# A change to a kernel

A Trainium2 kernel in Tile. Each change is traced through the code before it is run; then its result is given, and at the end why.

## The inputs

The reference program's inputs, by name, type and shape:

~~~text
x: float32 [1250, 1024]
src: int32 [20000]
dst: int32 [20000]
L0_gnn_ln_in_g: float32 [1024]
L0_gnn_ln_in_b: float32 [1024]
L0_gnn_W1: float32 [1024, 512]
L0_gnn_b1: float32 [512]
L0_gnn_W2: float32 [512, 256]
L0_gnn_b2: float32 [256]
L0_gnn_layer_Wa: float32 [3, 256, 256]
L0_gnn_layer_ba: float32 [3, 256]
L0_gnn_layer_Wb: float32 [3, 256, 256]
L0_gnn_layer_bb: float32 [3, 256]
L0_gnn_layer_ng: float32 [3, 256]
L0_gnn_layer_nb: float32 [3, 256]
L0_gnn_Wd1: float32 [256, 512]
L0_gnn_bd1: float32 [512]
L0_gnn_Wd2: float32 [512, 1024]
L0_gnn_bd2: float32 [1024]
L0_gnn_out_g: float32 [1024]
L0_gnn_out_b: float32 [1024]
L1_gnn_W_self0: float32 [1024, 1024]
L1_gnn_W_neigh0: float32 [1024, 1024]
L1_gnn_b0: float32 [1024]
L1_gnn_W_self1: float32 [1024, 1024]
L1_gnn_W_neigh1: float32 [1024, 1024]
L1_gnn_b1: float32 [1024]
~~~

## The kernel

This version passes the check below. Parts that the changes do not touch are left out, as marked.

~~~python
from contextlib import ExitStack
import numpy as np
import concourse.bass as bass
import concourse.tile as tile
from concourse import mybir
from concourse.masks import make_identity
from concourse._compat import with_exitstack
F32 = mybir.dt.float32
F32R = mybir.dt.float32r
BF16 = mybir.dt.bfloat16
F16 = mybir.dt.float16
I32 = mybir.dt.int32
AF = mybir.ActivationFunctionType
ALU = mybir.AluOpType
AX = mybir.AxisListType
PSUM = bass.MemoryType.PSUM
DRAM = bass.MemoryType.DRAM
P = 128
N = 1250
NG = 4
NN = N + NG
NT = 10
D = 1024
DH = 512
DB = 256
E = 20000
ET = (E + P - 1) // P
CAP = 4095
GT = 5
NGR = (ET + GT - 1) // GT
WIN = [(0, 16), (5, 21), (11, 31), (19, 39), (25, 51)]
GW, GWL = 50, 21
WMAX = 26
AW = NN + 16
CH = [(0, 418), (418, 418), (836, 418)]
NH = 5
NP = NT * P
HD = D // 2
CL = [(0, 384), (384, 512), (896, 358)]
CL_T = [(0, 3), (3, 7), (7, 10)]
PCH = [(0, 1), (2, 3), (4, 5), (6, 7), (8, 9)]
PW = 256
EPS = 1e-5
C_G, C_B, C_B1, C_BA, C_BD1 = 0, 8, 16, 20, 26
NVEC = 30
def gz(t):
    return P if t < NT - 1 else N - (NT - 1) * P + NG
def rz(t):
    return P if t < NT - 1 else N - (NT - 1) * P
@with_exitstack
def tile_gnn(ctx, tc, x, es, vecs, W1, W2, b2, Wa, Wb, bb, ng, nb, Wd1, Wd2, bd2, og, ob,
             Ws0, Wn0, b0l, Ws1, Wn1, b1l, out):
    nc = tc.nc
    V, S, G, T = nc.vector, nc.scalar, nc.gpsimd, nc.tensor
    dram = ctx.enter_context(tc.tile_pool(name="dram", bufs=1, space=DRAM))
    const = ctx.enter_context(tc.tile_pool(name="const", bufs=1))
    small = ctx.enter_context(tc.tile_pool(name="small", bufs=5))
    ring = ctx.enter_context(tc.tile_pool(name="ring", bufs=3))
    psp = tc.alloc_tile_pool(name="ps", bufs=4, space=PSUM, reuse_waits="tile")
    A_d = dram.tile([P, NT, NN], F32, name="A_d")
    A_g = dram.tile([P, NT, NN], F32, name="A_g")
    xg_d = dram.tile([NG, D], F32, name="xg_d")
    x1_d = dram.tile([NT, P, D], F32, name="x1_d")
    h1_d = dram.tile([NT, P, D], F32, name="h1_d")
    def bcast(ap, n):
        return bass.AP(tensor=ap.tensor, offset=ap.offset, ap=[[0, P], [1, n]])
    vec = const.tile([P, NVEC], F32, name="vec")
    ident = const.tile([P, P], F32, name="ident")
    epsc = const.tile([P, 1], F32, name="epsc")
    ones = const.tile([P, P], F32, name="ones")
    onesr = const.tile([2, P], F32R, name="onesr")
    def stats_to_rstd(mv, n):
        sd = small.tile([P, 1], F32, name="sd")
        S.activation(sd[:n], mv[:n, 1:2], AF.Sqrt, bias=epsc[:n])
        rs = small.tile([P, 1], F32, name="rs")
        V.reciprocal(rs[:n], sd[:n])
        return rs
    def bnstats(src, n, width):
        k = (width + 511) // 512
        st = small.tile([P, 2, 6], F32, name="st")
        for i in range(k):
            V.bn_stats(st[:n, i, :], src[:n, i * 512:min(width, i * 512 + 512)])
        mv = small.tile([P, 2], F32, name="mv")
        V.bn_aggr(mv[:n], st[:n, :k, :])
        return mv
    def mm3(ps, a_hi, a_lo, b_hi, b_lo, start, stop):
        T.matmul(ps, a_hi, b_hi, start=start, stop=False)
        T.matmul(ps, a_hi, b_lo, start=False, stop=False)
        T.matmul(ps, a_lo, b_hi, start=False, stop=stop)
    def pst(name, tag="ps", dt=F32):
        return psp.tile([P, 512], dt, name=name, tag=tag)
    def wraw():
        return ring.tile([P, 512], F32, name="wraw")
    def split_w(raw, hi, lo, eng=V):
        S.activation(hi, raw, AF.Copy)
        return eng.tensor_sub(lo, raw, hi.bitcast(F32))
    def inv_std(vs, n):
        sd = small.tile([P, 1], F32, name="sd")
        S.activation(sd[:n], vs[:n, 0:1], AF.Sqrt, bias=epsc[:n], scale=1.0 / D)
        rs = small.tile([P, 1], F32, name="rs")
        V.reciprocal(rs[:n], sd[:n])
        return rs
    def row_stats(src, n, s1, junk):
        nm = small.tile([P, 1], F32, name="nmm")
        V.tensor_scalar(nm[:n], s1[:n], -1.0 / D, None, ALU.mult)
        vs = small.tile([P, 1], F32, name="vs")
        S.activation(junk[:n], src[:n], AF.Square, bias=nm[:n], accum_out=vs[:n])
        return nm, inv_std(vs, n)
    def normalize(t_, n, nm, rs):
        nb_ = small.tile([P, 1], F32, name="nb_")
        V.tensor_mul(nb_[:n], nm[:n], rs[:n])
        S.activation(t_[:n], t_[:n], AF.Identity, bias=nb_[:n], scale=rs[:n])
    def relu_split(ps, w, bias, hi, lo, pool, width, act, eng=V):
        y = pool.tile([P, width], F32, name="ysp", tag="ysp", bufs=2)
        S.activation(y[:, :w], ps[:, :w], AF.Relu, bias=bias)
        if act:
            S.activation(hi, y[:, :w], AF.Copy)
        else:
            V.tensor_copy(hi, y[:, :w])
        eng.tensor_sub(lo, y[:, :w], hi.bitcast(F32))
    def load_x_rows(dst, t):
        n = rz(t)
        nc.sync.dma_start(dst[:n], x[t * P:t * P + n])
        if n < P:
            nc.sync.dma_start(dst[n:n + NG], xg_d)
    Ap = tc.alloc_tile_pool(name="A1", bufs=1, reuse_waits="tile")
    S1 = tc.alloc_tile_pool(name="S1", bufs=1, reuse_waits="tile")
    epsc0 = S1.tile([P, 1], F32, name="epsc0")
    est = S1.tile([P, 2 * NGR * GT + 3 * (NGR + 1) + 3 * GT], I32, name="est")
# ... lines 130 to 138 left out
    def fetch_x(t):
        xs[t] = S1.tile([P, D], F32, name=f"xs{t}", tag="xs", bufs=4)
        load_x_rows(xs[t], t)
# ... lines 142 to 144 left out
    zr = S1.tile([NP - NN, 64], F32, name="zr")
    G.memset(zr, 0.0)
    for dst in (xg_d, x1_d[NT - 1, gz(NT - 1):], h1_d[NT - 1, gz(NT - 1):]):
        k = dst.shape[0]
        nc.sync.dma_start(dst.rearrange("g (k c) -> g k c", c=64), zr[:k].unsqueeze(1).broadcast_to([k, D // 64, 64]))
# ... lines 150 to 153 left out
    def bn(t):
        st = small.tile([P, 2, 6], F32, name="st")
        for i in range(2):
            V.bn_stats(st[:, i], xs[t][:, i * 512:i * 512 + 512])
        return st
    def bn_mv(st, t):
        mv = small.tile([P, 2], F32, name="mv")
        V.bn_aggr(mv, st)
        return mv
    def bn_std(mv):
        sd = small.tile([P, 1], F32, name="sd")
        S.activation(sd, mv[:, 1:2], AF.Sqrt, bias=epsc)
        return mv, sd
    def bn_norm(t, mv, sd, cols=((0, D),)):
        rs = small.tile([P, 1], F32, name="rs")
        V.reciprocal(rs, sd)
        for lo, hi in cols:
            V.tensor_scalar(xs[t][:, lo:hi], xs[t][:, lo:hi], mv[:, 0:1], rs, ALU.subtract, ALU.mult)
            yield
    def warm_up(n):
        pw = pst("pw")
        for _ in range(n):
            T.matmul(pw[:, :256], iq[:, :P], iq[:, :256], start=True, stop=True)
    WA, WB = 0, 8
    order = {mybir.EngineType.DVE, mybir.EngineType.Activation, mybir.EngineType.Pool, mybir.EngineType.PE}
    with tc.high_priority(), tc.manual_schedule(engines=order):
        V.memset(epsc, EPS)
        S.activation(epsc0, epsc, AF.Sqrt)
        V.memset(ones, 1.0)
        iq = S1.tile([P, NT * WMAX], F16, name="iq")
        G.iota(iq, pattern=[[1, NT * WMAX]], base=1, channel_multiplier=0, allow_small_or_imprecise_dtypes=True)
        ir = S1.tile([P, P], BF16, name="ir")
        G.iota(ir, pattern=[[1, P]], base=0, channel_multiplier=0, allow_small_or_imprecise_dtypes=True)
        make_identity(nc, ident)
        dd, dn, blk = (S1.tile([P, NGR, GT], I32, name=nm_) for nm_ in ("dd", "dn", "blk"))
        va, vn = (S1.tile([P, NGR, GT], F32, name=nm_) for nm_ in ("va", "vn"))
        rp = S1.tile([P, NGR * GT, 2], BF16, name="rp")
        qp = S1.tile([P, NGR * GT, 2], F16, name="qp")
        q4 = S1.tile([P, NGR], F32, name="q4")
        vcnt = S1.tile([P, 1], F32, name="vcnt")
        anci = S1.tile([1, NGR + 1], I32, name="anci")
        ac, ad = (S1.tile([1, NGR + 1], F32, name=nm_) for nm_ in ("ac", "ad"))
        acnt = S1.tile([1, 2], F32, name="acnt")
# ... lines 197 to 206 left out
        V.scalar_tensor_tensor(va, vn, 1.0, va, ALU.mult, ALU.mult, accum_out=vcnt)
# ... lines 208 to 213 left out
        flf = S1.tile([1, 1], F32, name="flf")
        V.tensor_scalar(flf, pc[:1, 0:1], E + 2 * NGR + 0.5, None, ALU.is_lt)
        fli = S1.tile([1, 1], I32, name="fli")
        V.tensor_copy(fli, flf)
        warm_up(WB)
    def pairs(ap):
        return ap.unsqueeze(len(ap.shape)).broadcast_to(list(ap.shape) + [2])
# ... lines 221 to 233 left out
    cb = S1.tile([P, NGR], F32, name="cb")
    carry = {}
    def ln_x(t):
# ... lines 237 to 244 left out
        junk = S1.tile([P, D], BF16, name="junk", tag="junk", bufs=1)
        s1 = small.tile([P, 1], F32, name="s1")
# ... lines 247 to 249 left out
    pa = {}
    onehot = {}
    LOOK = 1
    def one_hots(g):
        k = min(GT, ET - g * GT)
        R = S1.tile([P, GT, P], BF16, name="R", tag="R", bufs=LOOK + 2)
# ... lines 256 to 258 left out
        Q = []
        for j in range(0, k, 2):
            n = min(2, k - j)
            m = NT * (WIN[j][1] - WIN[j][0])
            q = S1.tile([P, n, m], BF16, name=f"Q{j}", tag=f"Q{j}", bufs=LOOK + 2)
# ... lines 264 to 272 left out
    def edge_tile(e):
        g, j = divmod(e, GT)
        R, Q = onehot[g]
# ... lines 276 to 285 left out
        if g < NGR - 1:
            carry[g] = S1.tile([P, NT, 1], F32, name="carry", tag="carry", bufs=4)
# ... lines 288 to 292 left out
    def ahead(g):
        nonlocal n_oh
        while n_oh < min(NGR, g):
            one_hots(n_oh)
            n_oh += 1
    def some_edges(k):
        nonlocal n_ed
        for _ in range(k):
            ahead(n_ed // GT + LOOK + 1)
            if n_ed < ET:
                edge_tile(n_ed)
                n_ed += 1
    flag = nc.values_load(fli[0:1, 0:1], min_val=0, max_val=1)
    bases = []
    for g0, g1, top in ((1, NGR - 1, AW - GW), (NGR - 1, NGR, AW - GWL)):
        on = [nc.values_load_multi_w_load_instructions(
            anci[0:1, g0:g1], engines=[eng], min_val=0, max_val=top,
            skip_runtime_bounds_check_because="the bases are node numbers, limited above before the load")[1]
            for eng in (mybir.EngineType.Activation, mybir.EngineType.Pool)]
        bases += zip(*on)
    with tc.If(flag > 0):
        acc = Ap.tile([P, NT, AW], F32, name="acc", tag="A")
        V.memset(acc, 0.0)
        general_adjacency(tc, psp, acc[:, :, :N], (esrc, est[:, ne:2 * ne]), ident, ones, x, A_g, xg_d)
        A = Ap.tile([P, NT, AW], F32R, name="A", tag="A")
        nc.sync.dma_start(A.bitcast(F32)[:, :, :NN], A_g)
    hpool = tc.alloc_tile_pool(name="H", bufs=1, side="right", reuse_waits="tile")
    hf = [hpool.tile([P, 5, DB], F32, name=f"hf{i}") for i in range(2)]
    def new_h(i):
        return [[hpool.tile([P, 5, DB], F32R, name=f"h{i}{s}{j}", tag=f"h{s}{j}", bufs=2) for j in range(2)]
                for s in "hl"]
    B1 = tc.alloc_tile_pool(name="B1", bufs=1, side="right", reuse_waits="tile")
    W1h = B1.tile([P, 8, DH], F32R, name="w1h")
    W1l = B1.tile([P, 8, DH], F32R, name="w1l")
    b1c = const.tile([P, 4], F32, name="b1c")
    def fetch_W1(k):
        if k not in raws:
            if k < 7:
                raws[k] = B1.tile([P, DH], F32, name=f"w1r{k}", tag="yh" if k % 2 else "yl", bufs=2)
            else:
                raws[k] = wraw()
            nc.sync.dma_start(raws[k], W1[k * P:(k + 1) * P])
    def split_W1(k):
        raw = raws[k]
        split_w(raw, W1h[:, k], W1l[:, k], G)
    h0 = {}
    def new_h0(c):
        return [B1.tile([P, 8, PW + 2], F32R, name=f"h0{s}{c}", tag=f"h0{s}", bufs=2) for s in "hl"]
    def transpose_x(c, ks=(0, 2, 4, 6)):
        tiles = PCH[c]
        w = sum(gz(t) for t in tiles)
        if c not in h0:
            h0[c] = new_h0(c)
# ... lines 346 to 358 left out
    b2c = S1.tile([P, DB], F32, name="b2c")
    W2h, W2l = (hpool.tile([P, 4, DB], F32R, name=f"w2{s}", tag=f"h{s}0", bufs=2) for s in "hl")
    def load_W2():
        for i in range(2):
            raw = wraw().rearrange("p (k f) -> p k f", k=2)
            nc.sync.dma_start(raw, W2[i * 256:(i + 1) * 256].rearrange("(k p) f -> p k f", p=P))
            split_w(raw, W2h[:, 2 * i:2 * i + 2], W2l[:, 2 * i:2 * i + 2], G)
    yt = {}
    def y_chunk(c, f, per):
        w = sum(gz(t) for t in PCH[c])
        if f % 2 == 0:
            yt[c, f // 2] = (B1.tile([P, 2, PW], F32R, name="yh", tag="yh", bufs=2),
                             B1.tile([P, 2, PW], F32R, name="yl", tag="yl", bufs=2))
# ... lines 372 to 374 left out
        else:
            ps = pst("ps_y")
            fs = slice(f * P, f * P + P)
            for k in range(8):
                mm3(ps[:, :w], W1h[:, k, fs], W1l[:, k, fs], h0[c][0][:, k, :w], h0[c][1][:, k, :w],
                    k == 0, k == 7)
                some_edges((k + 1) * per // 8 - k * per // 8)
        relu_split(ps, w, b1c[:, f:f + 1], yh[:, f % 2, :w], yl[:, f % 2, :w], S1, PW, f % 2 == 0, V)
    hh, hl = new_h("i")
    def h_rows(t):
        n = gz(t)
        o = (t % 2) * P
        ps = pst("ps_h")
        for k in range(4):
            yh, yl = yt[t // 2, k // 2]
            mm3(ps[:n, :DB], yh[:, k % 2, o:o + n], yl[:, k % 2, o:o + n], W2h[:, k], W2l[:, k], k == 0, k == 3)
        i, j = t // 5, t % 5
        V.tensor_add(hf[i][:n, j], ps[:n, :DB], b2c[:n])
        S.activation(hh[i][:n, j], hf[i][:n, j], AF.Copy)
        G.tensor_sub(hl[i][:n, j], hf[i][:n, j], hh[i][:n, j].bitcast(F32))
    for k in range(3, 7):
        fetch_W1(k)
# ... lines 397 to 400 left out
    HEAD = 256
    with tc.manual_schedule(engines=order):
        std0 = bn_std(bn_mv(st0, 0))
        split_W1(0)
        std1 = bn_std(bn_mv(bn(1), 1))
        parts = [bn_norm(t, *std, ((0, HEAD), (HEAD, D))) for t, std in enumerate((std0, std1))]
        for part in 2 * parts:
            next(part)
        mv2 = bn_mv(bn(2), 2)
# ... lines 410 to 425 left out
        for k in range(8):
            for f in range(4):
                fs = slice(f * P, f * P + P)
                mm3(first[f][:, :PW + 2], W1h[:, k, fs], W1l[:, k, fs], h0[0][0][:, k], h0[0][1][:, k],
                    k == 0, k == 7)
            if k == 0:
# ... lines 432 to 452 left out
    NC = len(PCH)
    SLOTS = 13
# ... lines 455 to 476 left out
    WD2 = tc.alloc_tile_pool(name="WD2", bufs=1, reuse_waits="tile")
    asum = WD2.tile([P, NN], F32, name="asum", tag="wd2_3")
    C3 = tc.alloc_tile_pool(name="C3", bufs=1, reuse_waits="tile")
    bd2c, obc = (C3.tile([P, D], F32, name=nm_) for nm_ in ("bd2c", "obc"))
    B2 = tc.alloc_tile_pool(name="B2", bufs=1, side="right", reuse_waits="tile")
    identr = B2.tile([P, P], F32R, name="identr")
    V.tensor_copy(identr, ident)
    dg_d = dram.tile([P, NN], F32, name="dg_d")
    def degrees():
        for c0, w in CL:
            ps = pst("ps_d")
            T.matmul(ps[:, :w], ones, asum[:, c0:c0 + w], start=True, stop=True)
            V.tensor_scalar(asum[:, c0:c0 + w], ps[:, :w], -1.0, 1.0, ALU.add, ALU.max)
            nc.sync.dma_start(dg_d[:, c0:c0 + w], asum[:, c0:c0 + w])
    L = {}
    loads = {}
    def load_wab(i, eng=G):
        wh, wl = (B2.tile([P, 4, DB], F32R, name=f"wab{s}{i}", tag=f"w{i % 2}{s}") for s in "hl")
        for j, src in enumerate((Wa, Wb)):
            raw = wraw().rearrange("p (k f) -> p k f", k=2)
            nc.sync.dma_start(raw, src[i].rearrange("(k p) f -> p k f", p=P))
            split = split_w(raw, wh[:, 2 * j:2 * j + 2], wl[:, 2 * j:2 * j + 2], eng)
            loads["wab"] = split
        L[i] = dict(ps={}, w=(wh, wl))
    def begin_layer(i):
        ngc, nbc = (B2.tile([P, DB], F32, name=nm_, tag=nm_, bufs=1) for nm_ in ("ngc", "nbc"))
        bbr = wraw()[0:1, :DB]
        bbl = wraw()[0:1, :DB]
        bbc = B2.tile([2, DB], F32R, name="bbc", bufs=1)
        nc.sync.dma_start(bbr, bass.AP(tensor=bb.tensor, offset=bb.offset + i * DB, ap=[[DB, 1], [1, DB]]))
        split_w(bbr, bbc[0:1], bbl)
        nc.sync.dma_start(bbc[1:2].bitcast(F32), bbl)
        nc.sync.dma_start(ngc, bcast(ng[i], DB))
        loads["nb"] = nc.sync.dma_start(nbc, bcast(nb[i], DB))
        z = new_z(("zh", "zl")) + new_z(("z1h", "z1l")) if i else z_first + new_z(("z1h", "z1l"))
        L[i].update(vecs=(bbc, ngc, nbc), z=z)
    def new_z(names):
        return [[B2.tile([P, NN], F32R, name=f"{nm_}{k}", tag=f"{nm_}{k}") for k in range(2)] for nm_ in names]
    def agg(i, c, t0, t1, fs=(0, 1)):
        c0, w = CL[c]
        for f in fs:
            if t0 == 0:
                L[i]["ps"][c, f] = pst("ps_z", "pa")
            ps = L[i]["ps"][c, f]
            for t in range(t0, t1):
                n = gz(t)
                for s, hx in enumerate((hh, hl)):
                    T.matmul(ps[:, :w], hx[t // 5][:n, t % 5, f * P:(f + 1) * P], A[:n, t, c0:c0 + w],
                             start=(t == 0 and s == 0), stop=(t == NT - 1 and s == 1))
            if t1 == NT:
                zh, zl = L[i]["z"][:2]
                cs = slice(c0, c0 + w)
                S.activation(zh[f][:, cs], ps[:, :w], AF.Copy)
                V.tensor_sub(zl[f][:, cs], ps[:, :w], zh[f][:, cs].bitcast(F32))
    def z1_chunk(i, c):
        c0, w = CL[c]
        cs = slice(c0, c0 + w)
        zh, zl, z1h, z1l = L[i]["z"]
        wh, wl = L[i]["w"]
        for f in range(2):
            ps = pst("ps_z1")
            for k in range(2):
                mm3(ps[:, :w], wh[:, k, f * P:(f + 1) * P], wl[:, k, f * P:(f + 1) * P],
                    zh[k][:, cs], zl[k][:, cs], k == 0, k == 1)
            bias = vec[:, C_BA + 2 * i + f:C_BA + 2 * i + f + 1]
            relu_split(ps, w, bias, z1h[f][:, cs], z1l[f][:, cs], B2, 512, f == 0)
    def z2_rows(i, t, nh, nl):
# ... lines 544 to 552 left out
        z2 = B2.tile([P, DB], F32, name="z2", tag="z2", bufs=2)
# ... lines 554 to 563 left out
    def load_Wd1():
        wd1h, wd1l = (B2.tile([P, 2, DH], F32R, name=f"wd1{s}", tag=f"w1{s}") for s in "hl")
        wd1.extend((wd1h, wd1l))
        for k in range(2):
            raw = wraw()
            nc.sync.dma_start(raw, Wd1[k * P:(k + 1) * P])
            split_w(raw, wd1h[:, k], wd1l[:, k], G)
    def load_Wd2(k):
        both = WD2.tile([P, 2, D], F32R, name=f"wd2_{k}", tag=f"wd2_{k}")
        hi, lo = wd2[k] = both[:, 0], both[:, 1]
        for i in range(2):
            raw = wraw()
            fs = slice(i * 512, i * 512 + 512)
            nc.sync.dma_start(raw, Wd2[k * P:(k + 1) * P, fs])
            split_w(raw, hi[:, fs], lo[:, fs], G)
    z_first = new_z(("zh", "zl"))
    load_wab(1)
# ... lines 581 to 588 left out
    for i in range(3):
        nh, nl = new_h(i)
        def rows(*ts):
            for t in ts:
                z2_rows(i, t, nh, nl)
        z1_chunk(i, 0)
        z1_chunk(i, 1)
        rows(0, 1)
        agg(i, 2, 0, 5, (0,))
        rows(2, 3)
        agg(i, 2, 5, NT, (0,))
        if i == 1:
            degrees()
            load_Wd2(2)
        rows(4)
        agg(i, 2, 0, NT, (1,))
        rows(5, 6)
        if i == 2:
            break
        z1_chunk(i, 2)
        hh, hl = nh, nl
        agg(i + 1, 0, 0, 4)
        rows(7, 8, 9)
        begin_layer(i + 1)
        agg(i + 1, 1, 0, 4)
# ... lines 614 to 630 left out
    AD = Ap.tile([P, NT, AW], F32R, name="AD", tag="A")
# ... lines 632 to 634 left out
    hT_all = [[B2.tile([P, NN], F32R, name=f"hT{s}{f}", tag=f"{nm_}{f}") for f in range(2)]
              for s, nm_ in enumerate(("zh", "zl"))]
    def hidden_in(c):
        tiles = PCH[c]
        w = sum(gz(t) for t in tiles)
        if c:
            c0 = tiles[0] * P
            hT[c] = [[hT_all[s][f][:, c0:c0 + w] for f in range(2)] for s in range(2)]
        else:
            hT[c] = [[B2.tile([P, PW], F32R, name=f"hT{s}{f}") for f in range(2)] for s in range(2)]
# ... lines 645 to 652 left out
    def hidden(c):
        w = sum(gz(t) for t in PCH[c])
        th, tl = hT[c]
        for f in range(4):
            dh, dl = d1[c, f // 2]
            ps = pst("ps_d1")
            for k in range(2):
                mm3(ps[:, :w], wd1[0][:, k, f * P:(f + 1) * P], wd1[1][:, k, f * P:(f + 1) * P],
                    th[k][:, :w], tl[k][:, :w], k == 0, k == 1)
            relu_split(ps, w, vec[:, C_BD1 + f:C_BD1 + f + 1], dh[:, f % 2, :w], dl[:, f % 2, :w], B2, 512,
                       f % 2 == 0)
    urow, vrow, stat = {}, {}, {}
    def decode_mm(t, between=None):
# ... lines 666 to 668 left out
        for i in range(2):
            fs = slice(i * 512, i * 512 + 512)
            ps = pst("ps_dd")
            for k in range(4):
                dh, dl = d1[t // 2, k // 2]
                mm3(ps[:n], dh[:, k % 2, o:o + n], dl[:, k % 2, o:o + n], wd2[k][0][:, fs], wd2[k][1][:, fs],
                    k == 0, k == 3)
            res.append(ps)
            if between is not None and i == 0:
                transpose_x1(between)
        return res
    def decode_sum(t, res):
        n = gz(t)
        ut = urow[t]
        acc = small.tile([P, 2], F32, name="acc2")
        for i, ps in enumerate(res):
            fs = slice(i * 512, i * 512 + 512)
            V.scalar_tensor_tensor(ut[:n, fs], ps[:n], 1.0, ut[:n, fs], ALU.mult, ALU.add,
                                   accum_out=acc[:n, i:i + 1])
        s1 = small.tile([P, 1], F32, name="s1")
        V.tensor_add(s1[:n], acc[:n, 0:1], acc[:n, 1:2])
        stat[t] = row_stats(ut, n, s1, junk3)
    def decode_norms(t):
        n = gz(t)
        ut, vt = urow.pop(t), vrow[t]
        nm, rs = stat.pop(t)
        V.scalar_tensor_tensor(ut[:n], ut[:n], nm[:n], ogc[:n], ALU.add, ALU.mult)
        s2 = small.tile([P, 1], F32, name="s2")
        V.scalar_tensor_tensor(vt[:n], ut[:n], rs[:n], vt[:n], ALU.mult, ALU.add, accum_out=s2[:n])
        nm, rs = row_stats(vt, n, s2, ut)
        normalize(vt, n, nm, rs)
        nc.scalar.dma_start(x1_d[t, :n], vt[:n])
    for t in range(2):
        vrow[t] = hpool.tile([P, D], F32, name=f"vt{t}", tag=f"hl{t}", bufs=2)
        load_x_rows(vrow[t], t)
        urow[t] = hpool.tile([P, D], F32, name=f"ut{t}", tag=f"hh{t}", bufs=2)
        G.tensor_add(urow[t], vrow[t], bd2c)
        G.tensor_add(vrow[t], vrow[t], obc)
    def norm_consts(pool, *tags):
        ogc = pool.tile([P, D], F32, name="ogc", tag=tags[0])
        nc.sync.dma_start(ogc, bcast(og, D))
        return ogc, pool.tile([P, D], BF16, name="junk3", tag=tags[1])
    hidden_in(0)
    z1_chunk(2, 2)
    hidden(0)
    rows(7)
    hidden_in(1)
    rows(8)
    rows(9)
    ogc, junk3 = norm_consts(B2, "w0h", "w0l")
    res = decode_mm(0)
# ... lines 720 to 733 left out
    X1 = tc.alloc_tile_pool(name="X1", bufs=1, side="right", reuse_waits="tile")
    XT = X1.tile([P, 8, NP], F32, name="XT", tag="x")
    G.memset(XT[:, :, NN:], 0.0)
    WP = tc.alloc_tile_pool(name="WP", bufs=4, side="right", reuse_waits="tile")
    TQ = tc.alloc_tile_pool(name="TQ", bufs=4, side="right", reuse_waits="tile")
    QR = tc.alloc_tile_pool(name="QR", bufs=2, side="right", reuse_waits="tile")
    S3 = tc.alloc_tile_pool(name="S3", bufs=1, side="right", reuse_waits="tile")
    def decode_load(t):
        n = gz(t)
        vt = vrow[t] = S3.tile([P, D], F32, name="vt", tag="vt", bufs=4)
        if t < 2:
            nc.sync.dma_start(vt, x1_d[t])
            return
        load_x_rows(vt, t)
        ut = urow[t] = S3.tile([P, D], F32, name="ut", tag="ut", bufs=3)
        G.tensor_add(ut[:n], vt[:n], bd2c[:n])
        G.tensor_add(vt[:n], vt[:n], obc[:n])
    def transpose_x1(t):
        n = gz(t)
        vt = vrow.pop(t)
        for g in range(2):
            pt = pst("pt3", "pa").rearrange("p (k c) -> p k c", c=P)
            for k in range(4):
                kk = 4 * g + k
                T.transpose(pt[:, k, :n], vt[:n, kk * P:(kk + 1) * P], ident[:n, :n])
            S.activation(XT[:, 4 * g:4 * g + 4, t * P:t * P + n], pt[:, :, :n], AF.Copy)
    LAYER = [(Ws0, Wn0), (Ws1, Wn1)]
    COLS = {1: ((0, 0), (1, 1), 1), 2: ((0, 0), None, 0), 3: ((0, 1), (1, 1), -1), 4: ((1, 0), (0, 0), -1),
            5: ((1, 1), None, 0), 6: ((0, 0), (0, 1), 1), 7: ((1, 0), (1, 1), 1)}
    ROWS = {1: ((0, 0), (1, 1), ALU.add), 2: ((0, 1), (1, 1), ALU.add), 3: ((0, 0), None, None),
            4: ((1, 1), None, None), 5: ((0, 0), (1, 0), ALU.add), 6: ((0, 1), (0, 0), ALU.subtract),
            7: ((1, 0), (1, 1), ALU.subtract)}
    HN = NH * P
    stage = wraw
    def w_cols(i, M, k, slot, eng=G):
        a, b, sign = COLS[M]
        raw = stage()
        nc.sync.dma_start(raw, LAYER[i][a[0]][k * P:(k + 1) * P, a[1] * HD:(a[1] + 1) * HD])
        if b is not None:
            other = stage()
            nc.sync.dma_start(other, LAYER[i][b[0]][k * P:(k + 1) * P, b[1] * HD:(b[1] + 1) * HD])
            eng.tensor_tensor(raw, raw, other, ALU.add if sign > 0 else ALU.subtract)
        split_w(raw, slot[:, 0], slot[:, 1])
        return slot
    def w_slot():
        return WP.tile([P, 2, HD], F32R, name="w", tag="w")
    def t_rows(M, at):
        def part(which, half):
            return (MT if which else XT)[:, :, half * HN:(half + 1) * HN][at]
        a, b, op = ROWS[M]
        src = part(*a)
        shape = list(src.shape)
        if b is not None:
            other, src = src, QR.tile(shape, F32, name="traw", tag="raw")
            G.tensor_tensor(src, other, part(*b), op)
        if len(shape) == 2:
            both = TQ.tile([P, 2, HN], F32R, name="th", tag="t")
            hi, lo = both[:, 0], both[:, 1]
        else:
            hi, lo = (TQ.tile(shape, F32R, name=f"t{nm_}", tag="t") for nm_ in "hl")
        S.activation(hi, src, AF.Copy)
        V.tensor_sub(lo, src, hi.bitcast(F32))
        return hi, lo
    class Ahead:
        def __init__(self, make, todo):
            self.make, self.todo, self.made, self.n = make, todo, {}, 0
        def upto(self, n):
            while self.n < min(n, len(self.todo)):
                self.made[self.n] = self.make(*self.todo[self.n])
                self.n += 1
        def pop(self, n):
            return self.made.pop(n)
    def t_k(M, k):
        return t_rows(M, (slice(None), k))
    w3 = {}
    for t in (2, 3):
        decode_load(t)
    ogc, junk3 = norm_consts(S3, "ogc", "junk3")
    for t in (0, 1):
        decode_load(t)
    t3 = Ahead(t_k, [(3, k) for k in range(8)])
    for t in range(2, NT + 1):
        if t < NT:
            res = decode_mm(t, t - 3 if t >= 4 else None)
        if t == 2:
            transpose_x1(0)
        if t >= 3:
            decode_norms(t - 1)
        if t < NT:
            decode_sum(t, res)
            if t + 2 < NT:
                decode_load(t + 2)
        if t in (6, 7, 8, 9):
            w3[t - 6] = w_cols(0, 3, t - 6, w_slot(), V)
        if t in (7, 8, 9):
            t3.upto(t - 6)
    C3.release()
    WD2.release()
    Ap.release()
    Ap = tc.alloc_tile_pool(name="A2", bufs=1, reuse_waits="tile")
    R4 = tc.alloc_tile_pool(name="R4", bufs=1, reuse_waits="tile")
    psp.release()
    ps4 = tc.alloc_tile_pool(name="ps4", bufs=7, space=PSUM, reuse_waits="tile")
    def pst(name, tag="p"):
        return ps4.tile([P, 512], F32, name=name, tag=tag, bufs=7 if tag == "p" else 1)
    n_stage = 0
    def stage():
        nonlocal n_stage
        n_stage += 1
        return R4.tile([P, HD], F32, name="stage", bufs=6) if n_stage % 3 else wraw()
    def bias_rows(b):
        bc = R4.tile([P, D], F32, name="bc")
        nc.sync.dma_start(bc, bcast(b, D))
        return bc
    bc = bias_rows(b0l)
    dgb = R4.tile([P, NN], F32, name="dgb")
    nc.sync.dma_start(dgb, dg_d)
    NA = 8
    def new_A():
        return (Ap.tile([P, NA, AW], F32R, name="Aa", tag="Aa"), Ap.tile([P, NT - NA, AW], F32R, name="Ab", tag="Ab"))
    def A_of(t):
        return A[0][:, t] if t < NA else A[1][:, t - NA]
    def load_A(t):
        n = gz(t)
        nc.sync.dma_start(A_of(t).bitcast(F32)[:, :NN], A_d[:, t])
        V.tensor_sub(A_of(t)[:n, t * P:t * P + n], A_of(t)[:n, t * P:t * P + n].bitcast(F32), ident[:n, :n])
    def c_half(pool, name, tag):
        return pool.tile([P, NH, HD], F32, name=name, tag=tag, bufs=1)
    def nodes(half, t):
        return gz(t + NH * half)
    in_order = tc.manual_schedule(engines={mybir.EngineType.PE})
    in_order.__enter__()
    def mm_k(pss, tl, k, w):
        for t, ps in enumerate(pss):
            n = slice(t * P, (t + 1) * P)
            mm3(ps, tl[0][:, n], tl[1][:, n], w[:, 0], w[:, 1], k == 0, k == 7)
    c12 = c_half(R4, "c12", "c12")
    pss = [pst("ps_m") for _ in range(NH)]
    A = new_A()
    for k in range(8):
        mm_k(pss, t3.pop(k), k, w3[k])
        for t in range(NT * k // 8, NT * (k + 1) // 8):
            load_A(t)
        if k < 4:
            w3[k + 4] = w_cols(0, 3, k + 4, w_slot())
        t3.upto(k + 5)
    for t in range(NH):
        V.tensor_add(c12[:, t], pss[t], bc[:, HD:])
    for c0, w in CH:
        V.reciprocal(dgb[:, c0:c0 + w], dgb[:, c0:c0 + w])
    def load_q(rows, f, parts=((0, NT),)):
        raw = QR.tile([P, NT, P], F32, name="qraw", tag="raw")
        q = [TQ.tile([P, NT, P], F32R, name=f"q{nm_}", tag="t") for nm_ in "hl"]
        for t0, t1 in parts:
            nc.sync.dma_start(raw[:, t0:t1], rows[t0:t1, :, f * P:(f + 1) * P].rearrange("t p f -> p t f"))
        for t0, t1 in parts:
            S.activation(q[0][:, t0:t1], raw[:, t0:t1], AF.Copy)
            V.tensor_sub(q[1][:, t0:t1], raw[:, t0:t1], q[0][:, t0:t1].bitcast(F32))
        return q
    def mean_T(qs, fs, by_tile=(), between=None):
        pss = [[pst("ps_A") for _ in CH] for _ in fs]
        parts = [[(j, c, t) for j in range(len(fs)) for c in range(len(CH)) for t in range(t0, t1)]
                 for t0, t1 in by_tile or ((0, NT),)]
        for part in parts:
            if by_tile:
                part.sort(key=lambda jct: (jct[0], jct[2], jct[1]))
            for j, c, t in part:
                n, (c0, w) = gz(t), CH[c]
                if by_tile and c == 0:
                    between(j, t)
                for s in range(2):
                    T.matmul(pss[j][c][:, :w], qs[j][s][:n, t], A_of(t)[:n, c0:c0 + w], start=(t == 0 and s == 0),
                             stop=(t == NT - 1 and s == 1))
        for j, f in enumerate(fs):
            for c, (c0, w) in enumerate(CH):
                V.tensor_mul(MT[:, f, c0:c0 + w], pss[j][c][:, :w], dgb[:, c0:c0 + w])
    def h1_row(c, half, t, cols):
        n, tt = nodes(half, t), t + NH * half
        S.activation(c[:n], c[:n], AF.Relu)
        nc.scalar.dma_start(h1_d[tt, :n, cols * HD:(cols + 1) * HD], c[:n])
    def h1_T(c, half, t, cols):
        n, tt = nodes(half, t), t + NH * half
        pt = pst("pt3", "pa").rearrange("p (k c) -> p k c", c=P)
        for k in range(4):
            T.transpose(pt[:, k, :n], c[:n, k * P:(k + 1) * P], ident[:n, :n])
        S.activation(XT[:, 4 * cols:4 * cols + 4, tt * P:tt * P + n], pt[:, :, :n], AF.Copy)
    stats = {}
    def out_stats(c, half, t, cols):
        n, tt = rz(t + NH * half), t + NH * half
        if tt not in stats:
            stats[tt] = small.tile([P, 2, 6], F32, name="st6", bufs=NT + 1)
        V.bn_stats(stats[tt][:n, cols], c[:n])
    def out_row(cs, half, t):
        n, tt = rz(t + NH * half), t + NH * half
        mv = small.tile([P, 2], F32, name="mv")
        V.bn_aggr(mv[:n], stats.pop(tt)[:n])
        sd = small.tile([P, 1], F32, name="sd")
        S.activation(sd[:n], mv[:n, 1:2], AF.Sqrt, bias=epsc[:n])
        rs = small.tile([P, 1], F32, name="rs")
        V.reciprocal(rs[:n], sd[:n])
        for j, c in enumerate(cs):
            V.tensor_scalar(c[:n], c[:n], mv[:n, 0:1], rs[:n], ALU.subtract, ALU.mult)
            nc.sync.dma_start(out[tt * P:tt * P + n, j * HD:(j + 1) * HD], c[:n])
    def residual(c, half, cols):
        for t in range(NH):
            n = nodes(half, t)
            nc.sync.dma_start(c[:n, t], x1_d[t + NH * half, :n, cols * HD:(cols + 1) * HD])
    def add_bias(blk, t):
        half, cols = WHERE[blk]
        n = nodes(half, t)
        G.tensor_add(C[blk][:n, t], C[blk][:n, t], bc[:n, cols * HD:(cols + 1) * HD])
    ADDS = {3: ((12, 1), (22, 1)), 6: ((22, 1),), 2: ((21, 1), (22, -1)), 1: ((22, 1), (11, 1)),
            4: ((21, 1), (11, 1)), 5: ((12, 1), (11, -1)), 7: ((11, 1),)}
    BIAS = {3: (22,), 2: (11, 21), 4: (12,)}
    WHERE = {11: (0, 0), 12: (0, 1), 21: (1, 0), 22: (1, 1)}
    done = []
    def transposes(most=1):
        for _ in range(min(most, len(done))):
            c, half, cols, t = done.pop(0)
            h1_T(c[:, t], half, t, cols)
    R5 = MT = None
    X1_AT = {(0, 4): 7, (1, 0): 8, (1, 4): 9}
    PARTS = ((0, NH), (NH, NA), (NA, NT))
    q2 = [load_q(x1_d, f, PARTS) for f in range(2)]
    for i in range(2):
        last = i == 1
        order = [3, 6, 2, 1, 4, 5, 7] if last else [6, 2, 1, 4, 5, 7]
        ends = {}
        for M in order:
            for blk, _ in ADDS[M]:
                ends[blk] = M
        rows = h1_d if last else x1_d
        by_k = order[:-1] if last else order
        steps = [(M, k) for M in by_k for k in range(8)]
        W = Ahead(lambda M, k: w_cols(i, M, k, w_slot()), steps)
        tk = Ahead(t_k, steps)
        fs = (4, 5, 6, 7, 0, 1, 2, 3) if last else range(8)
        def between(j, t):
            nonlocal R5, MT
            if not last:
                if (j, t) in X1_AT:
                    transpose_x1(X1_AT[j, t])
                if (j, t) == (1, NA):
                    S3.release()
                    R5 = tc.alloc_tile_pool(name="R5", bufs=1, side="right", reuse_waits="tile")
                    MT = R5.tile([P, 8, NP], F32, name="MT")
                    G.memset(MT[:, :, NN:], 0.0)
                return
            if j == 0:
                return
            transposes()
            if t == NH - 1:
                for tt in range(NA, NT):
                    load_A(tt)
        q = [load_q(rows, fs[2])]
        mean_T(q2, fs[:2], ((0, NA), (NA, NT)), between)
        for j in range(2, 8):
            if j < 7:
                q.append(load_q(rows, fs[j + 1]))
            else:
                tk.upto(2)
            mean_T(q[:1], fs[j:j + 1])
            q.pop(0)
            if j >= 4:
                W.upto(j - 3)
        if last:
            c12 = c_half(R4, "c12", "c12")
        cb = Ap.tile([P, 2 * NH, HD], F32, name="cb", tag="Aa")
        C = {12: c12, 22: cb[:, :NH], 21: cb[:, NH:], 11: c_half(Ap, "c11", "Ab")}
        if last:
            residual(C[12], 0, 1)
            residual(C[22], 1, 1)
        fresh = set() if last else {21, 11, 22}
        def add_to(M, t, ps):
            for blk, sign in ADDS[M]:
                half, cols = WHERE[blk]
                n = nodes(half, t)
                c = C[blk][:n, t]
                src = c if blk not in fresh else c12[:n, t] if blk == 22 else bc[:n, cols * HD:(cols + 1) * HD]
                if sign > 0:
                    V.tensor_add(c, ps[:n], src)
                else:
                    V.tensor_sub(c, src, ps[:n])
                if ends[blk] != M:
                    continue
                if not last:
                    h1_row(C[blk][:, t], half, t, cols)
                    done.append((C[blk], half, cols, t))
                    continue
                later.append((blk, t))
        later = []
        def finish(most=1):
            for _ in range(min(most, len(later))):
                blk, t = later.pop(0)
                half, cols = WHERE[blk]
                out_stats(C[blk][:, t], half, t, cols)
                if blk in (21, 11):
                    out_row((C[blk][:, t], C[blk + 1][:, t]), half, t)
        for s, (M, k) in enumerate(steps):
            if k == 0:
                pss = [pst("ps_m") for _ in range(NH)]
            mm_k(pss, tk.pop(s), k, W.pop(s))
            if k == 7:
                for t in range(NH):
                    if t == 2:
                        W.upto(s + 5)
                        tk.upto(s + 5)
                    add_to(M, t, pss[t])
                fresh -= {blk for blk, _ in ADDS[M]}
            elif last:
                finish()
            else:
                transposes()
                if M == 5 and k == 6:
                    A = new_A()
            W.upto(s + 5)
            tk.upto(s + 5)
            if last:
                for blk, t in [(blk, t) for blk in BIAS.get(M, ()) for t in range(NH)][k::8]:
                    add_bias(blk, t)
            if last:
                if (M, k) == (3, 4):
                    residual(C[21], 1, 0)
                if (M, k) == (6, 4):
                    residual(C[11], 0, 0)
                if (M, k) == (5, 3):
                    W7 = X1.tile([P, 8, 2, HD], F32R, name="W7", tag="x")
                if M == 5 and 3 <= k < 7:
                    for kk in (2 * k - 6, 2 * k - 5):
                        w_cols(i, order[-1], kk, W7[:, kk], (V, G)[kk % 2])
            elif M == 7:
                load_A(k)
                if k == 1:
                    bc = bias_rows(b1l)
                if k in (5, 6):
                    q2 = [load_q(h1_d, 4 + j, PARTS) for j in range(k - 4)] if k == 5 else q2 + [load_q(h1_d, 5, PARTS)]
    tl = t_rows(7, (slice(None), slice(None), slice(0, P)))
    for t in range(NH):
        nxt = t_rows(7, (slice(None), slice(None), slice((t + 1) * P, (t + 2) * P))) if t < NH - 1 else None
        ps = pst("ps_m")
        for k in range(8):
            mm3(ps, tl[0][:, k], tl[1][:, k], W7[:, k, 0], W7[:, k, 1], k == 0, k == 7)
        tl = nxt
        add_to(7, t, ps)
        later.sort(key=lambda bt: (bt[1], -bt[0]))
        finish(2)
    in_order.__exit__(None, None, None)
    R5.release()
    R4.release()
    ps4.release()
    QR.release()
    TQ.release()
    WP.release()
    X1.release()
    Ap.release()
def general_adjacency(tc, psp, acc, edges, ident, ones, x, A_g, xg_d):
    nc = tc.nc
    V, S, G, T = nc.vector, nc.scalar, nc.gpsimd, nc.tensor
    RD = 250
    with tc.tile_pool(name="gen", bufs=1, side="right") as g:
        ir = g.tile([P, P], F32, name="g_ir")
        G.iota(ir, pattern=[[1, P]], base=0, channel_multiplier=0, allow_small_or_imprecise_dtypes=True)
        iq = g.tile([P, NT * RD], F32, name="g_iq", tag="g_iq")
        G.iota(iq, pattern=[[1, NT * RD]], base=0, channel_multiplier=0, allow_small_or_imprecise_dtypes=True)
        ne = edges[0].shape[1]
        bi = g.tile([P, ne], I32, name="g_bi")
        ef = g.tile([P, 3, ne], F32, name="g_ef")
        V.tensor_scalar(bi, edges[0], 7, None, ALU.logical_shift_right)
        V.tensor_copy(ef[:, 1], bi)
        V.scalar_tensor_tensor(ef[:, 0], bi, float(-P), edges[0], ALU.mult, ALU.add)
        V.tensor_copy(ef[:, 2], edges[1])
        q2 = g.tile([P, 5, ne], F32, name="g_q2")
        v2 = g.tile([P, ne], F32, name="g_v2")
        for j in range(5):
            q = q2[:, j]
            V.tensor_scalar(q, ef[:, 2], float(-RD * j), None, ALU.add)
            V.tensor_scalar(v2, q, 0.0, None, ALU.is_ge)
            V.scalar_tensor_tensor(v2, q, float(RD), v2, ALU.is_lt, ALU.mult)
            V.scalar_tensor_tensor(q, ef[:, 1], float(RD), q, ALU.mult, ALU.add)
            V.scalar_tensor_tensor(q, q, 1.0, v2, ALU.add, ALU.mult)
            V.tensor_scalar(q, q, -1.0, None, ALU.add)
        R = g.tile([P, P], BF16, name="g_R")
        Q = g.tile([P, NT, RD], BF16, name="g_Q", tag="g_Q")
        with tc.For_i(0, ET, 1) as i:
            V.tensor_scalar(R, ir, ef[:, 0, bass.ds(i, 1)], None, ALU.is_equal)
            for j in range(5):
                V.tensor_scalar(Q.rearrange("p b d -> p (b d)"), iq, q2[:, j, bass.ds(i, 1)], None, ALU.is_equal)
                for m in range(5):
                    ps = psp.tile([P, 2, RD], F32, name="g_ps", tag="ps")
                    T.matmul(ps, R, Q[:, 2 * m:2 * m + 2], start=True, stop=True)
                    a = acc[:, 2 * m:2 * m + 2, j * RD:(j + 1) * RD]
                    V.tensor_add(a, ps, a)
        mx = g.tile([P, NT], F32, name="g_mx")
        V.tensor_reduce(mx, acc, AX.X, ALU.max)
        act = g.tile([P, NG, NT], F32, name="g_act")
        for j in range(NG):
            V.tensor_scalar(act[:, j], mx, float(CAP * (j + 1)) + 0.5, None, ALU.is_gt)
        actf = act.rearrange("p j b -> p (j b)")
        row = g.tile([P, 1], F32, name="g_row")
        V.tensor_reduce(row, actf, AX.X, ALU.add)
        tri = g.tile([P, P], F32, name="g_tri")
        prow = g.tile([P, P], F32, name="g_prow")
        G.iota(prow, pattern=[[1, P]], base=0, channel_multiplier=-1, allow_small_or_imprecise_dtypes=True)
        V.tensor_scalar(tri, prow, 0.0, None, ALU.is_gt)
        ps = psp.tile([P, 512], F32, name="g_pr", tag="ps")
        T.matmul(ps[:, 0:1], tri, row, start=True, stop=True)
        slot = g.tile([P, NG * NT + 1], F32, name="g_slot")
# ... lines 1141 to 1143 left out
        sel = g.tile([P, NG, NT, NG], F32, name="g_sel")
        sel2 = g.tile([P, NT, NG], F32, name="g_sel2")
# ... lines 1146 to 1152 left out
        gp = [psp.tile([P, 512], F32, name=f"g_gp{c}", tag="ps") for c in range(3)]
        cj = g.tile([P, N], F32, name="g_cj", tag="g_row")
# ... lines 1155 to 1162 left out
        gr = g.tile([NG, NN], F32, name="g_gr")
# ... lines 1164 to 1166 left out
        gc = g.tile([P, NT, NG], F32, name="g_gc")
        oh = g.tile([P, NT * P], F32, name="g_oh", tag="g_Q")
        rep = g.tile([P, P], F32, name="g_rep")
        junk = g.tile([P, N], F32, name="g_junk", tag="g_row")
        for b in range(NT):
            V.tensor_scalar(acc[:, b], acc[:, b], float(CAP), None, ALU.min)
        for s in range(NG):
            for b in range(NT):
                V.tensor_scalar(rep, ones, sel2[:, b, s:s + 1], None, ALU.mult)
                ps = psp.tile([P, 512], F32, name="g_po", tag="ps")
# ... lines 1177 to 1187 left out
        ar = g.tile([P, NN], F32R, name="g_ar", tag="g_row")
# ... lines 1189 to 1192 left out
        grr = g.tile([NG, NN], F32R, name="g_grr")
# ... lines 1194 to 1196 left out
        px = [psp.tile([P, 512], F32, name=f"g_px{c}", tag="ps") for c in range(2)]
        xt = g.tile([P, D], F32, name="g_xt", tag="g_iq")
# ... lines 1199 to 1204 left out
        xg = g.tile([NG, D], F32, name="g_xg")
# ... lines 1206 to 1208 left out
_PRE = "L0_gnn_"
_OUTS = [((1250, 1024), "float32")]
def kernel(**inputs):
    import concourse.bacc as _bacc
    import concourse.tile as _tile
    from concourse import mybir as _mybir
    from concourse.bass_utils import run_bass_kernel_spmd as _run
    a = {k: np.ascontiguousarray(v) for k, v in inputs.items()}
    def edges(v, fill):
        full = np.full(NGR * GT * P, fill, dtype=v.dtype)
        full[:E] = v
        return full.reshape(NGR * GT, P).T
    def cols(v):
        return v.reshape(-1, P).T
# ... lines 1223 to 1232 left out
    for k in ("W1", "W2", "b2", "layer_Wa", "layer_Wb", "layer_bb", "layer_ng", "layer_nb", "Wd1", "Wd2",
              "bd2", "out_g", "out_b"):
        named.append((k, a[_PRE + k]))
    for k in ("W_self0", "W_neigh0", "b0", "W_self1", "W_neigh1", "b1"):
        named.append(("l1_" + k, a["L1_gnn_" + k]))
    nc = _bacc.Bacc("TRN2", target_bir_lowering=False, num_devices=1, dynamic_dma_scratch_size=2048)
    arrays, args = {}, []
    for name, v in named:
        arrays[f"in_{name}_dram"] = v
        args.append(nc.dram_tensor(f"in_{name}_dram", v.shape, _mybir.dt.from_np(v.dtype),
                                   kind="ExternalInput").ap())
    for i, (shape, dtype) in enumerate(_OUTS):
        dt = _mybir.dt.from_np(np.dtype(dtype))
        args.append(nc.dram_tensor(f"out_{i}_dram", shape, dt, kind="ExternalOutput").ap())
# ... lines 1247 to 1251 left out
~~~

## The check

Each version is built for the chip and then run in the instruction-level simulator with its race detector on. The run must end, and the outputs must be finite and agree with the reference within bounds. A version can fail by a data race, a semaphore race, a deadlock, NaN or inf, wrong values, a read of memory that it has not written, or a refusal by the build. The simulator fills memory that was never written with NaN and refuses most reads of bytes that still belong to an earlier tile. Tile gives a tile its slot at its first write; tiles of one tag take their slots in the order in which the code first writes them, while other ready work may be reordered; a deadlock over slots is found when the kernel is built.

## Change 1, to the kernel above

~~~diff
--- before.py
+++ after.py
@@ -861,7 +861,7 @@
         return pool.tile([P, NH, HD], F32, name=name, tag=tag, bufs=1)
     def nodes(half, t):
         return gz(t + NH * half)
-    in_order = tc.manual_schedule(engines={mybir.EngineType.PE})
+    in_order = tc.manual_schedule(engines=order)
     in_order.__enter__()
     def mm_k(pss, tl, k, w):
         for t, ps in enumerate(pss):
~~~

### Trace

1. The diff has one hunk. `in_order = tc.manual_schedule(engines={mybir.EngineType.PE})` becomes `engines=order`. The region runs from `in_order.__enter__()` to `in_order.__exit__`. No instruction, shape or `bufs` changes. The tags allocated inside are "p" (7), "pa" (1), "w" (4), "t" (4), "raw" (2), "stage" (6), "wraw" (3), "Aa", "Ab", "c12", "bc" and "x".

2. What does `order` hold at that line? The name is first bound to the set {DVE, Activation, Pool, PE}. `order = [3, 6, 2, ...]` sits in the same function but runs later, inside `for i in range(2)`. The argument at the changed line is therefore the set, unless an omitted line rebinds it. Rebinding the name later leaves the set object unchanged. The effect is that DVE, ACT and Pool now issue in code order, while SP stays free.

3. Can a race appear? Pinned order adds ordering edges, and Tile still derives waits from the tile accesses, which are unchanged. The open risk is a slot wait on a reader that now sits behind the waiter in its queue. A cycle needs a tile whose first write is coded before the last reader of the tile that held the slot.

4. Tag "t", first loop. `t3.upto(t - 6)` for t=7,8,9 makes tiles 0..2. At k=0, `mm_k` reads tile 0, then `t3.upto(5)` makes 3 and 4, leaving 1..4 live in four slots. Tile 4 takes tile 0's slot, whose readers are coded earlier. At k=3, `upto(8)` makes tile 7 after tile 3 is read. Tag "w": `w3[k + 4]` follows the `mm_k` that reads `w3[k]`, so four tiles at most.

5. Tag "t" around `mean_T`. `q2` holds 2×2 = 4 tiles, all four slots. `q = [load_q(rows, fs[2])]` is coded before `mean_T(q2, ...)` and needs two more. Its first writes are `S.activation(q[0]..., AF.Copy)` on ACT and `V.tensor_sub(q[1]...)` on DVE. The earliest slots to free are those of `q2[0]`, read as `qs[0][s][:n, t]`. Does their last matmul depend on ACT or DVE work coded after that `load_q`?

6. PE order for i=0, `by_tile=((0, 8), (8, 10))`. Part one sorts by (j, t, c): j=0 t=0..7, then j=1 t=0..7. Part two runs j=0 t=8,9, then j=1 t=8,9. The last read of `q2[0]` is at (0, 9), in part two. Before it `between` fires at (0, 4) with `transpose_x1(7)` and at (1, 0) with `transpose_x1(8)`.

7. Inside `transpose_x1`, g=0 allocates `pst("pt3", "pa")`. The `pst` in force is the later definition, with `bufs=7 if tag == "p" else 1`, so "pa" has one bank in `ps4`. The tile is read by `S.activation(XT[...], pt[:, :, :n], AF.Copy)`. The g=1 transposes need the same bank and must wait for that activation.

8. The cycle, with ACT in code order:
   - ACT: the copy into the hi tile of `load_q(rows, 2)` waits for a "t" slot, freed only after matmul (0, 9).
   - PE: matmul (0, 9) is pinned behind the g=1 transposes of `transpose_x1(7)` at (0, 4).
   - Those transposes wait for "pa", freed by the g=0 activation.
   - That activation is coded after the blocked copy, on the same engine.
   With only PE pinned, ACT was free to take the `pt` copy first, as ready work of another tag. Pinning ACT removes that freedom, so the loop closes on every schedule.

9. Could another slot break it? The four `q2` tiles are all read in part two, those of `q2[1]` last at (1, 9). The `t3` tiles are gone, and their slots are the ones `q2` took. TQ has `bufs=4` and the `TQ.tile` calls give no override. No fifth slot exists.

10. Remaining places. For i=1 the same shape recurs: `load_q(rows, fs[2])` precedes `mean_T`, and `between` calls `transposes()`, whose `h1_T` also uses the single "pa" bank with an ACT copy. Also `load_A(8)` and `load_A(9)` put a `V.tensor_sub` behind the blocked DVE `tensor_sub`, while matmul (0, 8) reads `A_of(8)`. In `steps`, `tk.upto(s + 5)` and `W.upto(s + 5)` follow the `mm_k` of step s, leaving s+1..s+4 in four slots, which fits.

11. Weighing. The edit adds no access, so races, NaN and unwritten reads have no new source. The slot cycle of step 8 rests on printed lines and is met first, at i=0, ahead of the i=1 cycles. A deadlock over slots is found at build, which counts as a deadlock. The forecast is a deadlock reported when the kernel is built.

Verdict before the run: it deadlocks (chance of passing: 4 in 100).

### Result

The version deadlocked.

~~~text
DeadlockException: Deadlock detected!
Tile wraw_6184 (needed by I-6185, InstDMACopy from kernel.py::774) is waiting for a slot of tag 'wraw' (without tag= or offset=, a tile's tag is its name) of pool 'ring' (bufs=3); all of that tag's slots are held by wraw_5908, wraw_5990, wraw_6152.
Tile stage_6220 (needed by I-6221, InstDMACopy from kernel.py::771) is waiting for a slot of tag 'stage' (without tag= or offset=, a tile's tag is its name) of pool 'R4' (bufs=6); all of that tag's slots are held by stage_5910, stage_5988, stage_6068, stage_6070, stage_6154, stage_6182.
Tile bc_7466 (needed by I-7467, InstDMACopy from kernel.py::846) is waiting for a slot of tag 'bc' (without tag= or offset=, a tile's tag is its name) of pool 'R4' (bufs=1); all of that tag's slots are held by bc_5278.
Tile c12_8289 (needed by I-8292, InstDMACopy from kernel.py::940) is waiting for a slot of tag 'c12' (without tag= or offset=, a tile's tag is its name) of pool 'R4' (bufs=1); all of that tag's slots are held by c12_5284.
Tile qh_5512 (needed by I-5515, InstActivation from kernel.py::890) is waiting for a slot of tag 't' of pool 'TQ' (bufs=4); all of that tag's slots are held by qh_5488, qh_5500, ql_5489, ql_5501.
Tile qraw_5763 (needed by I-5766, InstDMACopy from kernel.py::888) is waiting for a slot of tag 'raw' of pool 'QR' (bufs=2); all of that tag's slots are held by qraw_5511, qraw_5691.
Tile pt3_5553 (needed by I-5554, InstMatmult from kernel.py::758) is waiting for a slot of tag 'pa' of pool 'ps4' (bufs=1); all of that tag's slots are held by pt3_5547.
If the tiles on a line above must be live at the same time, raise bufs= for their tag or give some of them another tag.
  line 1247, in kernel: with _tile.TileContext(nc) as tc:
~~~

## Trying a fix

Step 8 found it. Tile qh_5512 is the blocked copy's tile, with qh_5488, ql_5489, qh_5500 and ql_5501 as `q2`; pt3_5553 is the g=1 transpose tile and pt3_5547 the g=0 one. The other lines of the message wait downstream of these two.

~~~diff
--- before.py
+++ after.py
@@ -986,6 +986,6 @@
                 for tt in range(NA, NT):
                     load_A(tt)
+        mean_T(q2, fs[:2], ((0, NA), (NA, NT)), between)
         q = [load_q(rows, fs[2])]
-        mean_T(q2, fs[:2], ((0, NA), (NA, NT)), between)
         for j in range(2, 8):
             if j < 7:
~~~

Every matmul on `q2` now precedes the third load's copies in code, for both values of i, and all four engines stay pinned. One overlap remains: at M=7, k=6 the second `q2` load needs a slot whose tile step 47 still reads. Those matmuls follow in code but need only operands made earlier, so no cycle closes. The left-out lines lie outside the region, which leaves a small risk. Chance of passing: 88 in 100.

The patched version passed the check.

The run confirms that moving the third `load_q` behind `mean_T(q2, ...)` cures the fault for the check, with all four engines still pinned; the patched version was not run on a chip. With DVE in code order, that load's `V.tensor_sub` now follows the `V.tensor_mul` lines of `mean_T`, and so the last `q2[1]` matmuls; its ACT copies need no more of `q2` than the slot that matmul (0, 9) frees. Untested, the load could instead go into `between` at (1, `NA`), after matmul (0, 9) and the last transposes.

## Why change 1 failed

Tile gives a tile its slot at its first write, so on an engine pinned to code order a first write without a slot stops everything coded behind it. The reads that free the slot must not depend on that later work. The kernel's code had the same early load; what protected it at i=0 was an unpinned ACT, which could take the PSUM copy first.

On a chip. The build stops while the instructions are being ordered, so no program exists and nothing reaches a chip.

The trace in hindsight. Step 1's list of the tags allocated inside the region is incomplete: it leaves out "MT", "st6", "mv", "sd" and "rs", none of which the message names. Step 10 misses one overlap that remains at M=7, k=6, where the second `q2` load needs a slot that step 47 still reads; the passing run shows that it does no harm. Step 8 decided the case, resting on steps 5, 6 and 7. The deadlock needs ACT pinned, so the result answers for ACT the doubt of step 2 that left-out lines might rebind `order`; that DVE is pinned too still rests on those lines. Step 10's i=1 cycles were not run separately and the message does not name them. They come from the same early `load_q(rows, fs[2])`, so the patched version does not have them.

To carry over. When a change adds engines to `manual_schedule`, check each tile first written while its tag's slots are full: the readers that free a slot must not depend on work coded later on the newly pinned engine, including a copy that frees a one-slot PSUM tag.
